# A change to a kernel

A Trainium2 kernel in Tile for eight cores. Each change is traced through the code before it is run; then its result is given, and at the end why.

## The inputs

From the reference program:

~~~python
kernel_name = 'mk_adj_resnorm_d2_adj_128_e95858'
def setup_float32(seed: int = 0):
    np.random.seed(seed)
    _w = jnp.asarray
    def _rec_inputs():
        import jax
        import jax.numpy as jnp
        _gk = jax.random.key(0)
        x = -0.000929 + 1 * jax.random.normal(jax.random.fold_in(_gk, 1), (3327, 128), jnp.float32)
        _w = (1.0 + jnp.arange(3327, dtype=jnp.float32)) ** -0.5
        _w = _w / _w.mean()
        _pij = jnp.clip(0.00480914 * _w[:, None] * _w[None, :], 0.0, 1.0)
        _a = jax.random.uniform(jax.random.fold_in(_gk, 2), (3327, 3327)) < _pij
        _a = jnp.logical_or(_a, jnp.eye(3327, dtype=bool))
        _af = _a.astype(jnp.float32)
        adj = _af
        return x, adj
    x, adj = _rec_inputs()
    def _L0_gnn_setup():
        import jax, jax.numpy as jnp
        import numpy as np
        N = 8192
        D = 128
        EDGE_P = 0.005
        key = jax.random.key(0)
        kx, ka, kb = jax.random.split(key, 3)
        x = jax.random.normal(kx, (N, D), dtype=jnp.float32)
        adj = (jax.random.uniform(ka, (N, N)) < EDGE_P).astype(jnp.float32)
        adj = jnp.maximum(adj, jnp.eye(N, dtype=jnp.float32))
        beta = jax.random.uniform(kb, (1,), dtype=jnp.float32)
        return {'x': x, 'adj': adj, 'beta': beta}
    _L0_gnn_all = _L0_gnn_setup()
    _L0_gnn_in = {k: v for k, v in _L0_gnn_all.items() if k in ('beta', )}
    del _L0_gnn_all
    def _L1_gnn_setup():
        import jax, jax.numpy as jnp
        import numpy as np
        N = 1024
        D = 128
        H = 8
        key = jax.random.key(0)
        ks = jax.random.split(key, 7)
        s = (D * H) ** (-0.5)
        return {'x': jax.random.normal(ks[0], (N, D), dtype=jnp.float32), 'spatial_encoding': jax.random.normal(ks[1], (N, N), dtype=jnp.float32), 'edge_encoding': jax.random.normal(ks[2], (N, N), dtype=jnp.float32), 'Wq': jax.random.normal(ks[3], (D * H, D), dtype=jnp.float32) * s, 'Wk': jax.random.normal(ks[4], (D * H, D), dtype=jnp.float32) * s, 'Wv': jax.random.normal(ks[5], (D * H, D), dtype=jnp.float32) * s, 'Wo': jax.random.normal(ks[6], (D, D * H), dtype=jnp.float32) * s}
    _L1_gnn_all = _L1_gnn_setup()
    _L1_gnn_in = {k: v for k, v in _L1_gnn_all.items() if k in ('Wq', 'Wk', 'Wv', 'Wo', )}
    del _L1_gnn_all
    return {
        "x": x,
        "adj": adj,
        "L0_gnn_beta": _L0_gnn_in["beta"],
        "L1_gnn_Wq": _L1_gnn_in["Wq"],
        "L1_gnn_Wk": _L1_gnn_in["Wk"],
        "L1_gnn_Wv": _L1_gnn_in["Wv"],
        "L1_gnn_Wo": _L1_gnn_in["Wo"],
    }
def setup_inputs():
    return {k: jnp.asarray(v).astype(jnp.bfloat16) for k, v in setup_float32(0).items()}
~~~

## The kernel

This version passes the check below.

~~~python
import concourse.bass as bass
import concourse.tile as tile
from concourse import mybir
from concourse.masks import make_identity
from concourse.kernels.custom_comms.mesh import tile_mesh_allgather_device
N = 3327
NP = 3328
D = 128
H = 8
NT = 26
NBK = 7
BW = 480
WC = [60] * 6 + [56]
XW = NT * 60
HG = 4
GL = 417 * 128
PAD = 144
OTL = PAD + 53376
CH = 416
GROUPS = [list(range(8))]
BF = mybir.dt.bfloat16
F32 = mybir.dt.float32
ACTF = mybir.ActivationFunctionType
ALU = mybir.AluOpType
AX = mybir.AxisListType
PSUM = bass.MemoryType.PSUM
LR = 105
RT = [(0, 104), (104, 104), (208, 104), (312, 105)]
def input_shard_spec():
    return {}
def kernel(tc, ins, outs):
    nc = tc.nc
    x, adj, beta = ins["x"], ins["adj"], ins["L0_gnn_beta"]
    wq, wk, wv, wo = ins["L1_gnn_Wq"], ins["L1_gnn_Wk"], ins["L1_gnn_Wv"], ins["L1_gnn_Wo"]
    out = outs[0]
    pid = nc.partition_id()
    r416 = pid * 416
    r56 = pid * 56
    row_first = (r416 + 3326) % 3327
    row_last = (r416 + 415) % 3327
    off = 128 - pid * 16
    qkv_d = [nc.dram_tensor(n, [H, GL], BF) for n in ("q_scr", "k_scr", "v_scr")]
    ot_d = nc.dram_tensor("o_scr", [H + 1, OTL], F32)
    e_in = [nc.dram_tensor(f"e_own{b}", [128, NT * w], BF) for b, w in enumerate(WC)]
    e_d = [nc.dram_tensor(f"e_all{b}", [8, 128, NT * w], BF) for b, w in enumerate(WC)]
    pools = []
    def mkpool(name, bufs, **kw):
        p = tc.alloc_tile_pool(name=name, bufs=bufs, **kw)
        pools.append(p)
        return p
    persist = mkpool("persist", 1)
    lw = mkpool("lw", 1)
    epool = mkpool("epool", 2)
    qk = mkpool("qk", 2)
    ps_s = mkpool("ps_s", 2, space=PSUM)
    ps_v = mkpool("ps_v", 1, space=PSUM)
    pro = tc.alloc_tile_pool(name="pro", bufs=1)
    ident = persist.tile([128, 128], BF, name="ident")
    x1 = persist.tile([128, 4, D], F32, name="x1")
    woT = persist.tile([128, H, D], BF, name="woT")
    fin = persist.tile([128, 4, D], BF, name="fin")
    mhalf = persist.tile([128, 1], F32, name="mhalf")
    eps_l0 = persist.tile([128, 1], F32, name="eps_l0")
    x_nat = persist.tile([128, NT, D], BF, name="x_nat")
    xT = persist.tile([128, NP], BF, name="xT")
    nb = persist.tile([128, NP], F32, name="nb")
    xl = persist.tile([128, 4, D], BF, name="xl")
    xlT = persist.tile([128, 4, 128], BF, name="xlT")
    nl = persist.tile([128, 4], F32, name="nl")
    beta_bc = persist.tile([128, 1], F32, name="beta_bc")
    wT = [persist.tile([128, H, 128], BF, name=f"wT{i}") for i in range(3)]
    bnext = persist.tile([128, D], F32, name="bnext")
    bsend = persist.tile([128, D], F32, name="bsend")
    def load_rows(dst, src, t, eng):
        if t == 0:
            eng.dma_start(out=dst[0:1], in_=src[bass.ds(row_first, 1), :])
            eng.dma_start(out=dst[1:105], in_=src[bass.ds(r416, 104), :])
        elif t < 3:
            eng.dma_start(out=dst[0:105], in_=src[bass.ds(r416 + (104 * t - 1), 105), :])
        else:
            eng.dma_start(out=dst[0:104], in_=src[bass.ds(r416 + 311, 104), :])
            eng.dma_start(out=dst[104:105], in_=src[bass.ds(row_last, 1), :])
    def ln_a(h, nr):
        st = lw.tile([128, 6], F32, name="ln_st")
        mv = lw.tile([128, 2], F32, name="ln_mv", bufs=2)
        rs = lw.tile([128, 1], F32, name="ln_rs", bufs=2)
        nc.vector.bn_stats(out=st[:nr], in_=h)
        nc.vector.bn_aggr(out=mv[:nr], in_=st[:nr])
        nc.gpsimd.tensor_scalar(out=rs[:nr], in0=mv[:nr, 1:2], scalar1=1e-5, scalar2=None, op0=ALU.add)
        nc.gpsimd.tensor_tensor(out=rs[:nr], in0=rs[:nr], in1=mhalf[:nr], op=ALU.pow)
        return mv, rs
    def ln_b(h, nr, o, ln):
        nc.vector.tensor_scalar(out=o, in0=h, scalar1=ln[0][:nr, 0:1], scalar2=ln[1][:nr], op0=ALU.subtract, op1=ALU.mult)
    def big(name):
        return lw.tile([128, NP], BF, name=name, tag="big", bufs=3)
    def e_rows(b, dst, eng):
        if b < 6:
            eng.dma_start(out=dst[0:60], in_=adj[bass.ds(pid * 60 + BW * b, 60), :])
        else:
            eng.dma_start(out=dst[0:55], in_=adj[bass.ds(r56 + 2880, 55), :])
            eng.dma_start(out=dst[55:56], in_=adj[bass.ds((r56 + 2935) % 3327, 1), :])
    def e_load(b0):
        a = qk.tile([128, NP], BF, name="qT" if b0 == 0 else "kT") if b0 < 4 else big("adj_e")
        nc.gpsimd.memset(a[:, N:NP], 0.0)
        e_rows(b0, a[0:60, 0:N], nc.sync)
        if b0 < 6:
            e_rows(b0 + 1, a[60:120, 0:N], nc.sync)
        return a
    def stile(shape, dt):
        return ps_s.tile(shape, dt, name="s", tag="s")
    def l0_mask(cs, adjt, nr, c0, w):
        md = lw.tile([128, CH], F32, name="madd", bufs=2)
        nc.gpsimd.tensor_scalar(out=md[:nr, 0:w], in0=adjt[:nr, c0:c0 + w], scalar1=1e9, scalar2=-1e9,
                                op0=ALU.mult, op1=ALU.add)
        nc.vector.scalar_tensor_tensor(out=cs[:nr, c0:c0 + w], in0=cs[:nr, c0:c0 + w], scalar=beta_bc[:nr],
                                       in1=md[:nr, 0:w], op0=ALU.mult, op1=ALU.add)
    def l0_softmax(st, nm=8):
        nr = st["nr"]
        mx = lw.tile([128, 1], F32, name="mx")
        nc.vector.tensor_reduce(out=mx[:nr], in_=st["mxs"][:nr, 0:nm], op=ALU.max, axis=AX.X, negate=True)
        pr = big("pr")
        nc.gpsimd.memset(pr[:, N:NP], 0.0)
        sm = lw.tile([128, 1], F32, name="sm")
        nc.scalar.activation(out=pr[:nr, 0:N], in_=st["cs"][:nr, 0:N], func=ACTF.Exp, bias=mx[:nr], scale=1.0,
                             accum_out=sm[:nr])
        st["pr"], st["sm"] = pr, sm
        st["prT"] = lw.tile([128, NT, 106], BF, name="prT")
    def l0_tr(st, t0, n, mk):
        nr, n = st["nr"], min(n, NT - t0)
        p = mk([128, n, 128], BF)
        for k in range(n):
            nc.tensor.transpose(p[:, k, :nr], st["pr"][:nr, (t0 + k) * 128:(t0 + k + 1) * 128], ident[:nr, :nr])
        nc.vector.tensor_copy(out=st["prT"][:, t0:t0 + n, :nr], in_=p[:, 0:n, :nr])
    def l0_pv(st, t, mk, k0, k1):
        nr = st["nr"]
        if k0 == 0:
            st["po"] = mk([128, 128], F32)
        for k in range(k0, k1):
            nc.tensor.matmul(st["po"][:nr], st["prT"][:, k, :nr], x_nat[:, k, :], start=(k == 0), stop=(k == NT - 1))
    def l0_x(st, t):
        nr = st["nr"]
        rv = lw.tile([128, 1], F32, name="rv")
        nc.vector.reciprocal(out=rv[:nr], in_=st["sm"][:nr])
        hh = lw.tile([128, D], F32, name="hh")
        nc.vector.scalar_tensor_tensor(out=hh[:nr], in0=st["po"][:nr], scalar=rv[:nr], in1=xl[:nr, t, :],
                                       op0=ALU.mult, op1=ALU.add)
        st["hh"] = hh
        st["ln"] = ln_a(hh[:nr], nr)
    def l0_y(st, t):
        nr = st["nr"]
        x1b = lw.tile([128, D], BF, name="x1b")
        ln_b(st["hh"][:nr], nr, x1b[:nr], st["ln"])
        ln_b(st["hh"][:nr], nr, x1[:nr, t, :], st["ln"])
        st["x1b"] = x1b
    def l0_x1t(st, mk):
        nr = st["nr"]
        p = mk([128, 128], BF)
        nc.tensor.transpose(p[:, :nr], st["x1b"][:nr], ident[:nr, :nr])
        st["x1T"] = lw.tile([128, 128], BF, name="x1T")
        nc.vector.tensor_copy(out=st["x1T"][:, :nr], in_=p[:, :nr])
    def l0_qkv(st, t, i, k, mk, use_act):
        nr, i0 = st["nr"], RT[t][0]
        q0 = 0 if t == 0 else 1
        p = mk([128, 512], F32)
        nc.tensor.matmul(p[:nr], st["x1T"][:, :nr], wT[i][:].rearrange("c h m -> c (h m)")[:, k * 512:(k + 1) * 512],
                         start=True, stop=True)
        qs = lw.tile([128, 4, 128], BF, name="qs", bufs=6)
        o = qs[:nr].rearrange("p h m -> p (h m)")
        if use_act:
            nc.scalar.copy(out=o, in_=p[:nr])
        else:
            nc.vector.tensor_copy(out=o, in_=p[:nr])
        nc.sync.dma_start(out=qkv_d[i][4 * k:4 * k + 4, (i0 + q0) * 128:(i0 + nr) * 128].rearrange("h (i m) -> i h m", m=128),
                          in_=qs[q0:nr])
    def e_make(b0):
        a = adj_e[b0]
        nbk = 2 if b0 < 6 else 1
        w = WC[b0]
        ech = pro.tile([128, 2 * XW], BF, name="ech", bufs=2)
        ev = ech[:, 0:nbk * NT * w].rearrange("p (b t c) -> p b t c", b=nbk, c=w)
        for t0 in range(0, NT, 8):
            n = min(8, NT - t0)
            tag = "av" if t0 % 16 == 0 else "misc"
            p = ps_v.tile([128, 8, 128], BF, name=tag, tag=tag)
            for k in range(n):
                nc.tensor.transpose(p[:, k, :nbk * w], a[:nbk * w, (t0 + k) * 128:(t0 + k + 1) * 128], ident[:nbk * w, :nbk * w])
            nc.scalar.activation(out=ev[:, :, t0:t0 + n, :].rearrange("p b t c -> p t b c"),
                                 in_=p[:, 0:n, 0:nbk * w].rearrange("p t (b c) -> p t b c", c=w), func=ACTF.Exp, scale=2.0)
        for q in range(nbk):
            if b0 + q > 0:
                nc.scalar.dma_start(out=e_in[b0 + q][:, :], in_=ech[:, q * NT * w:(q + 1) * NT * w])
        return ech
    def e_gather(b):
        tile_mesh_allgather_device(tc, e_d[b][:, :, :], e_in[b][:, :], replica_groups=GROUPS)
    def e_fetch(b):
        e = epool.tile([128, 8 * XW], BF, name="E")
        w = WC[b]
        ev = e[:, 0:8 * NT * w]
        nc.sync.dma_start(out=ev.rearrange("p (r f) -> p r f", r=8), in_=e_d[b][:, :, :].rearrange("r p f -> p r f"))
        return ev.rearrange("p (r t c) -> p t r c", r=8, c=w)
    def misc(shape, dt):
        return ps_v.tile(shape, dt, name="misc", tag="misc")
    def alloc_qk():
        qT = qk.tile([128, NP], BF, name="qT")
        kT = qk.tile([128, NP], BF, name="kT")
        vA = qk.tile([128, NT, 80], BF, name="vA")
        nc.gpsimd.memset(qT[:], 0.0)
        nc.gpsimd.memset(kT[:], 1.0)
        nc.gpsimd.memset(vA[:, :, 64:80], 0.0)
        return {"qT": qT, "kT": kT, "vA": vA}
    def memset_v(h):
        h["vT"] = big("vT")
        nc.gpsimd.memset(h["vT"][:, 0:N], 1.0)
        nc.gpsimd.memset(h["vT"][:, N:NP], 0.0)
    def load_qk(h, hg, engs):
        for i, tl in enumerate((h["qT"], h["kT"], h["vT"])):
            for j in range(4):
                d = hg * 4 + j
                eng = engs[3] if i == 2 and j == 3 else engs[i]
                eng.dma_start(out=tl[32 * j:32 * j + 8, 0:N], in_=qkv_d[i][:, bass.ds(off + d * N, N)])
    def build_v(h, t0, n, mk):
        n = min(n, NT - t0)
        p = mk([128, n, 128], BF)
        for k in range(n):
            nc.tensor.transpose(p[:, k, :], h["vT"][:, (t0 + k) * 128:(t0 + k + 1) * 128], ident[:])
        nc.vector.tensor_copy(out=h["vA"][:, t0:t0 + n, 0:64].rearrange("p a (j c) -> p a j c", c=16),
                              in_=p[:, 0:n, :].rearrange("p a (j c) -> p a j c", c=32)[:, :, :, 0:16])
    prologue = tc.manual_schedule()
    prologue.__enter__()
    nc.scalar.preload_act_table_set("sqrt_and_others")
    nc.vector.memset(x_nat[:, NT - 1, :], 0.0)
    nc.vector.memset(xl[:], 0.0)
    ones_bf = pro.tile([128, 128], BF, name="ones_bf")
    nc.vector.memset(ones_bf[:], 1.0)
    nc.sync.dma_start(out=x_nat[:, 0:13, :], in_=x[0:1664, :].rearrange("(t p) c -> p t c", p=128))
    nc.scalar.dma_start(out=x_nat[:, 13:25, :], in_=x[1664:3200, :].rearrange("(t p) c -> p t c", p=128))
    nc.sync.dma_start(out=x_nat[0:127, 25, :], in_=x[3200:3327, :])
    load_rows(xl[:, 0, :], x, 0, nc.scalar)
    beta_sb = pro.tile([1, 1], BF, name="beta_sb")
    nc.scalar.dma_start(out=beta_sb[:], in_=beta[:].unsqueeze(0))
    make_identity(nc, ident[:])
    adj_e = {0: e_load(0)}
    adj_l0 = big("adj_l0")
    load_rows(adj_l0[:, 0:N], adj, 0, nc.scalar)
    nc.gpsimd.memset(mhalf[:], -0.5)
    nc.gpsimd.memset(eps_l0[:], 1e-7)
    half = pro.tile([128, 1], F32, name="half")
    nc.gpsimd.memset(half[:], 0.5)
    for t in range(1, 4):
        load_rows(xl[:, t, :], x, t, nc.gpsimd)
    adj_e[2] = e_load(2)
    wn = []
    for i, wsrc in enumerate((wq, wk, wv)):
        wt = pro.tile([128, 8, D], BF, name=f"w_nat{i}")
        nc.sync.dma_start(out=wt[:], in_=wsrc[:, :].rearrange("(b p) c -> p b c", p=128))
        wn.append(wt)
    wo_nat = pro.tile([128, 1024], BF, name="wo_nat")
    nc.sync.dma_start(out=wo_nat[:], in_=wo[:, :])
    adj_e[4] = e_load(4)
    md0 = epool.tile([128, 8 * XW], BF, name="E")[:, 0:2 * NP].bitcast(F32)
    for c0 in range(0, N, 3 * CH):
        w3 = min(3 * CH, N - c0)
        nc.gpsimd.tensor_scalar(out=md0[:LR, c0:c0 + w3], in0=adj_l0[:LR, c0:c0 + w3], scalar1=1e9, scalar2=-1e9,
                                op0=ALU.mult, op1=ALU.add)
    xsq = pro.tile([128, NP], BF, name="xsq")
    for t0 in (0, 13):
        p = stile([128, 13, 128], BF)
        for k in range(13):
            nc.tensor.transpose(p[:, k, :], x_nat[:, t0 + k, :], ident[:])
        src = p[:].rearrange("p a b -> p (a b)")
        nc.vector.tensor_copy(out=xT[:, t0 * 128:(t0 + 13) * 128], in_=src)
        nc.scalar.activation(out=xsq[:, t0 * 128:(t0 + 13) * 128], in_=src, func=ACTF.Square)
    nl2 = pro.tile([128, 4], F32, name="nl2")
    sqj = pro.tile([128, 128], F32, name="sqj")
    def local_norms(t0, t1):
        for t in range(t0, t1):
            nc.scalar.activation(out=sqj[:], in_=xl[:, t, :], func=ACTF.Square, accum_out=nl2[:, t:t + 1])
    def local_pow(t0, t1):
        nc.gpsimd.tensor_tensor(out=nl[:, t0:t1], in0=nl2[:, t0:t1], in1=half[:].to_broadcast([128, t1 - t0]), op=ALU.pow)
    def local_t(t0, t1):
        p = misc([128, t1 - t0, 128], BF)
        for t in range(t0, t1):
            nc.tensor.transpose(p[:, t - t0, :], xl[:, t, :], ident[:])
        nc.vector.tensor_copy(out=xlT[:, t0:t1, :], in_=p[:])
    local_norms(0, 1)
    local_pow(0, 1)
    hd = alloc_qk()
    local_t(0, 1)
    for c0 in range(0, NP, 1536):
        w = min(1536, NP - c0)
        p = stile([128, 3, 512], F32)
        for k in range(0, w, 512):
            ww = min(512, w - k)
            nc.tensor.matmul(p[:, k // 512, 0:ww], ones_bf[:], xsq[:, c0 + k:c0 + k + ww], start=True, stop=True)
        nc.scalar.activation(out=nb[:, c0:c0 + w], in_=p[:].rearrange("p a b -> p (a b)")[:, 0:w], func=ACTF.Sqrt)
    nc.scalar.preload_act_table_set("natural_log_exp_and_others")
    pb = misc([128, 1], F32)
    nc.tensor.matmul(pb[:], ones_bf[0:1, :], beta_sb[:], start=True, stop=True)
    nc.vector.tensor_copy(out=beta_bc[:], in_=pb[:])
    nr = LR
    cs0 = lw.tile([128, NP], F32, name="cs")
    st0 = {"nr": LR, "cs": cs0, "mxs": lw.tile([128, 8], F32, name="mxs")}
    for c0 in range(0, N, 3 * CH):
        w3 = min(3 * CH, N - c0)
        nc.scalar.activation(out=cs0[:nr, c0:c0 + w3], in_=nb[:nr, c0:c0 + w3], func=ACTF.Ln, scale=nl[:nr, 0:1], bias=eps_l0[:nr])
        nc.scalar.activation(out=cs0[:nr, c0:c0 + w3], in_=cs0[:nr, c0:c0 + w3], func=ACTF.Exp, scale=-1.0)
    def scores0(ci):
        c0 = ci * 3 * CH
        w3 = min(3 * CH, N - c0)
        p = stile([128, 3, 512], F32)
        for k in range(0, w3, CH):
            ww = min(CH, w3 - k)
            nc.tensor.matmul(p[:nr, k // CH, 0:ww], xlT[:, 0, :nr], xT[:, c0 + k:c0 + k + ww], start=True, stop=True)
        for k in range(0, w3, CH):
            ww = min(CH, w3 - k)
            nc.vector.scalar_tensor_tensor(out=cs0[:nr, c0 + k:c0 + k + ww], in0=p[:nr, k // CH, 0:ww], scalar=beta_bc[:nr],
                                           in1=cs0[:nr, c0 + k:c0 + k + ww], op0=ALU.mult, op1=ALU.mult)
        eng = nc.gpsimd if ci == 1 else nc.vector
        eng.tensor_tensor(out=cs0[:nr, c0:c0 + w3], in0=cs0[:nr, c0:c0 + w3], in1=md0[:nr, c0:c0 + w3], op=ALU.add)
    def max0(ci):
        c0 = ci * 3 * CH
        w3 = min(3 * CH, N - c0)
        nc.vector.tensor_reduce(out=st0["mxs"][:nr, ci:ci + 1], in_=cs0[:nr, c0:c0 + w3], op=ALU.max, axis=AX.X)
    scores0(0)
    scores0(1)
    max0(0)
    own0 = e_make(0)
    e0 = epool.tile([128, 8 * XW], BF, name="E")
    tile_mesh_allgather_device(tc, e0[:].rearrange("p (r f) -> p r f", r=8), own0[:, 0:XW], "R p f -> S p R f",
                               replica_groups=GROUPS)
    e_cur = e0[:].rearrange("p (r t c) -> p t r c", r=8, c=60)
    scores0(2)
    max0(2)
    max0(1)
    local_norms(1, 4)
    e_make(2)
    l0_softmax(st0, 3)
    def weight_t(i, tag):
        p = ps_v.tile([128, 8, 128], BF, name=tag, tag=tag)
        for b in range(8):
            nc.tensor.transpose(p[:, b, :], wn[i][:, b, :], ident[:])
        nc.vector.tensor_copy(out=wT[i][:].rearrange("c h m -> c m h"), in_=p[:].rearrange("c b (q h) -> c (b q) h", h=H))
    weight_t(0, "misc")
    weight_t(1, "av")
    adj_e[6] = e_load(6)
    for t0 in (0, 13):
        l0_tr(st0, t0, 13, stile)
    l0_pv(st0, 0, stile, 0, NT)
    weight_t(2, "misc")
    local_t(1, 4)
    e_make(4)
    l0_x(st0, 0)
    l0_y(st0, 0)
    l0_x1t(st0, stile)
    for k in range(2):
        for i in range(3):
            l0_qkv(st0, 0, i, k, stile, i != 1)
    memset_v(hd)
    load_qk(hd, 0, (nc.sync, nc.scalar, nc.gpsimd, nc.gpsimd))
    e_make(6)
    p = misc([128, 8, 128], BF)
    for h in range(H):
        nc.tensor.transpose(p[:, h, :], wo_nat[:].rearrange("o (m h) -> o h m", h=H)[:, h, :], ident[:])
    nc.vector.tensor_copy(out=woT[:], in_=p[:])
    for t0 in (0, 13):
        build_v(hd, t0, 13, stile)
    e_gather(1)
    local_pow(1, 4)
    nc.sync.dma_start(out=e_d[0][:, :, :].rearrange("r p f -> p r f"), in_=e0[:].rearrange("p (r f) -> p r f", r=8))
    nc.gpsimd.memset(fin[:], 0.0)
    nc.gpsimd.memset(bnext[:], 0.0)
    nc.gpsimd.memset(bsend[:], 0.0)
    zpad = pro.tile([H + 1, PAD], F32, name="zpad")
    nc.gpsimd.memset(zpad[:], 1.0)
    nc.gpsimd.memset(zpad[0:H], 0.0)
    nc.gpsimd.dma_start(out=ot_d[:, 0:PAD], in_=zpad[:])
    nc.gpsimd.dma_start(out=ot_d[:, PAD + 16 * N:OTL], in_=zpad[:])
    heads = {0: hd}
    prologue.__exit__(None, None, None)
    pro.release()
    work = mkpool("work", 5, reuse_waits="tile")
    small = mkpool("small", 1, reuse_waits="tile")
    def finish_tasks(t):
        i0, nr = RT[t]
        st = {}
        def load():
            st["orow"] = small.tile([128, H + 1, 128], F32, name="orow")
            nc.sync.dma_start(out=st["orow"][:nr],
                              in_=ot_d[:, bass.ds(PAD - off + i0 * 128, nr * 128)].rearrange("h (i m) -> i h m", m=128))
        def recip():
            st["rec"] = small.tile([128, 128], F32, name="rec")
            nc.vector.reciprocal(out=st["rec"][:nr], in_=st["orow"][:nr, H, :])
        def norm(h0):
            if h0 == 0:
                st["on"] = small.tile([128, H, 128], BF, name="on")
            nc.vector.tensor_mul(out=st["on"][:nr, h0:h0 + 4], in0=st["orow"][:nr, h0:h0 + 4, :],
                                 in1=st["rec"][:nr].unsqueeze(1).to_broadcast([nr, 4, 128]))
        def trans():
            p = misc([128, 8, 128], BF)
            for h in range(H):
                nc.tensor.transpose(p[:, h, :nr], st["on"][:nr, h, :], ident[:nr, :nr])
            st["oT"] = small.tile([128, H, 128], BF, name="oT")
            nc.vector.tensor_copy(out=st["oT"][:, :, :nr], in_=p[:, :, :nr])
        def proj():
            py = misc([128, D], F32)
            for h in range(H):
                nc.tensor.matmul(py[:nr], st["oT"][:, h, :nr], woT[:, h, :], start=(h == 0), stop=(h == H - 1))
            hh = st["hh"] = small.tile([128, D], F32, name="hh2")
            if t == 0:
                nc.vector.tensor_copy(out=bsend[0:1, :], in_=py[0:1])
            nc.vector.tensor_add(out=hh[:nr], in0=py[:nr], in1=x1[:nr, t, :])
            if t == 3:
                nc.vector.tensor_add(out=hh[:nr], in0=hh[:nr], in1=bnext[:nr])
            st["ln"] = ln_a(hh[:nr], nr)
        def done():
            ln_b(st["hh"][:nr], nr, fin[:nr, t, :], st["ln"])
        def swap():
            bevery = big("bevery")[:].bitcast(F32)[:, 0:8 * D].rearrange("p (r c) -> p r c", r=8)
            tile_mesh_allgather_device(tc, bevery, bsend[:], "R p f -> S p R f", replica_groups=GROUPS)
            nc.gpsimd.dma_start(out=bnext[104:105, :], in_=bevery[0:1, bass.ds((pid + 1) % 8, 1), :])
        tasks = [load, None, None, recip, lambda: norm(0), lambda: norm(4), trans, None, proj, None, done]
        return tasks + [swap] if t == 0 else tasks
    def store_rows(ts):
        nt = len(ts)
        every = big("every")[:, 0:8 * nt * D]
        tile_mesh_allgather_device(tc, every.rearrange("p (r f) -> p r f", r=8),
                                   fin[:, ts[0]:ts[0] + nt, :].rearrange("p a b -> p (a b)"),
                                   "R p f -> S p R f", replica_groups=GROUPS)
        ev = every.rearrange("p (r t c) -> p r t c", r=8, c=D)
        o7 = out[0:2912, :].rearrange("(r i) o -> i r o", i=416)
        for k, t in enumerate(ts):
            i0, nr = RT[t]
            p0 = 1 if t == 0 else 0
            g0 = i0 + p0 - 1
            eng = nc.sync
            eng.dma_start(out=o7[g0:g0 + nr - p0], in_=ev[p0:nr, 0:7, k, :])
            nr7 = nr if t < 3 else 104
            (eng if nt > 1 else nc.scalar).dma_start(out=out[2912 + g0:2912 + g0 + nr7 - p0, :], in_=ev[p0:nr7, 7, k, :])
    scale = float(D) ** -0.5
    def l0_tasks(t):
        st = {"nr": LR}
        nr = st["nr"]
        def begin():
            st["cs"] = lw.tile([128, NP], F32, name="cs")
            st["mxs"] = lw.tile([128, 8], F32, name="mxs")
            st["adj"] = big("adj_bg")
            load_rows(st["adj"][:, 0:N], adj, t, nc.sync)
        def chunk(c):
            c0, w = c * CH, min(CH, N - c * CH)
            def start():
                cs = st["cs"]
                nc.vector.tensor_scalar(out=cs[:nr, c0:c0 + w], in0=nb[:nr, c0:c0 + w], scalar1=nl[:nr, t:t + 1],
                                        scalar2=1e-7, op0=ALU.mult, op1=ALU.add)
            def rcp(q0):
                cs, qw = st["cs"], min(104, w - q0)
                nc.vector.reciprocal(out=cs[:nr, c0 + q0:c0 + q0 + qw], in_=cs[:nr, c0 + q0:c0 + q0 + qw])
            def mult():
                cs = st["cs"]
                p = misc([128, CH], F32)
                nc.tensor.matmul(p[:nr, 0:w], xlT[:, t, :nr], xT[:, c0:c0 + w], start=True, stop=True)
                nc.vector.tensor_mul(out=cs[:nr, c0:c0 + w], in0=p[:nr, 0:w], in1=cs[:nr, c0:c0 + w])
            def mask():
                l0_mask(st["cs"], st["adj"], nr, c0, w)
            def cmax():
                nc.vector.tensor_reduce(out=st["mxs"][:nr, c:c + 1], in_=st["cs"][:nr, c0:c0 + w], op=ALU.max, axis=AX.X)
            return [start] + [lambda q0=q0: rcp(q0) for q0 in range(0, w, 104)] + [mult, mask, cmax]
        tasks = [begin]
        for c in range(8):
            tasks += chunk(c)
        tasks += [lambda: l0_softmax(st), None]
        tasks += [lambda t0=t0: l0_tr(st, t0, 4, misc) for t0 in range(0, NT, 4)]
        tasks += [lambda k0=k0: l0_pv(st, t, misc, k0, min(k0 + 7, NT)) for k0 in range(0, NT, 7)]
        tasks += [lambda: l0_x(st, t), lambda: l0_y(st, t), lambda: l0_x1t(st, misc)]
        tasks += [lambda i=i, k=k: l0_qkv(st, t, i, k, misc, False) for k in range(2) for i in range(3)]
        return tasks
    gs = []
    for t0 in range(0, 24, 3):
        for j in range(4):
            gs.append([(t0 + q, (j + q) % 4) for q in range(3)])
    gs += [[(24, 0), (24, 1), (24, 2)], [(25, 0), (25, 1), (25, 2)], [(24, 3), (25, 3)]]
    NG = len(gs)
    flat = [p for g in gs for p in g]
    first = {j: min(i for i, p in enumerate(flat) if p[1] == j) for j in range(4)}
    final = {j: max(i for i, p in enumerate(flat) if p[1] == j) for j in range(4)}
    units = [(hg, b) for hg in range(HG) for b in range(NBK)]
    pend = []
    def emit_av(item):
        hg, b, pr, pairs, av, base = item
        vA = heads[hg]["vA"]
        for k, (t, j) in enumerate(pairs):
            nc.tensor.matmul(av[32 * j:32 * j + 32, 0:8 * WC[b]], vA[:, t, 16 * j:16 * j + 32], pr[:, k, :],
                             start=(base + k == first[j]), stop=(base + k == final[j]))
        if base + len(pairs) == len(flat):
            osb = small.tile([128, BW], F32, name="osb", bufs=2)
            nw = min(BW, N - b * BW)
            nc.vector.tensor_copy(out=osb[:, 0:nw], in_=av[:, 0:nw])
            for j in range(4):
                c0 = PAD + (hg * 4 + j) * N + b * BW
                (nc.sync if j % 2 else nc.gpsimd).dma_start(out=ot_d[:, c0:c0 + nw], in_=osb[32 * j:32 * j + 9, 0:nw])
    with tc.manual_schedule(engines={mybir.EngineType.PE}):
        bg, gap, gcount = [], 2, 0
        for ui, (hg, b) in enumerate(units):
            w = 8 * WC[b]
            if b == 0:
                fl = finish_tasks(hg - 1) if hg > 0 else []
                if hg == 3:
                    bg = [None, None] + [f for f in fl for f in (f, None)] + [None, lambda: store_rows([0, 1, 2])]
                else:
                    bg = l0_tasks(hg + 1)
                    if fl:
                        bg = bg[:4] + fl + bg[4:]
                bg = [None, None] + bg
            e_next = None
            if hg == 0 and b + 2 < NBK:
                e_gather(b + 2)
            av = ps_v.tile([128, 512], F32, name="av")
            h = heads[hg]
            base = 0
            for gi, pairs in enumerate(gs):
                n = len(pairs)
                if gi == 2 and ui + 1 < len(units):
                    e_next = e_fetch(units[ui + 1][1])
                s = stile([128, 3, 512], F32)
                for k, (t, j) in enumerate(pairs):
                    nc.tensor.matmul(s[:, k, 0:w], h["kT"][32 * j:32 * j + 9, t * 128:(t + 1) * 128],
                                     h["qT"][32 * j:32 * j + 9, b * BW:b * BW + w], start=True, stop=True)
                pe = work.tile([128, 3, BW], BF, name="pe", bufs=3)
                nc.scalar.activation(out=pe[:, 0:n, 0:w], in_=s[:, 0:n, 0:w], func=ACTF.Exp, scale=scale)
                pm = work.tile([128, 3, BW], BF, name="pm")
                ts = [t for t, _ in pairs]
                def cut(tl):
                    return tl[:, 0:n, 0:w].rearrange("p t (r c) -> p t r c", r=8)
                if ts[0] == ts[-1]:
                    ev = e_cur[:, ts[0]].unsqueeze(1).to_broadcast([128, n, 8, w // 8])
                else:
                    ev = e_cur[:, ts[0]:ts[0] + n]
                nc.vector.tensor_mul(out=cut(pm), in0=cut(pe), in1=ev)
                pend.append((hg, b, pm[:, :, 0:w], pairs, av, base))
                base += n
                gcount += 1
                if gcount % 2 == 0:
                    while len(pend) > 2:
                        emit_av(pend.pop(0))
                elif bg:
                    task = bg.pop(0)
                    if task:
                        task()
                if hg + 1 < HG and b == NBK - 1:
                    assert not bg, (hg, len(bg))
                    if gi == 0:
                        heads[hg + 1] = alloc_qk()
                        memset_v(heads[hg + 1])
                        load_qk(heads[hg + 1], hg + 1, (nc.sync, nc.gpsimd, nc.sync, nc.gpsimd))
                    elif gi >= 18 and gi % 2 == 0 and (gi - 18) // 2 * 4 < NT:
                        build_v(heads[hg + 1], (gi - 18) // 2 * 4, 4, misc)
            e_cur = e_next
        while pend:
            emit_av(pend.pop(0))
        for f in finish_tasks(3):
            if f:
                f()
    store_rows([3])
    for pool in reversed(pools):
        pool.release()
~~~

## The check

Each version is built for the chip and then run in the instruction-level simulator with its race detector on. The run must end, and the outputs must be finite and agree with the reference within bounds. A version can fail by a data race, a semaphore race, a deadlock, NaN or inf, wrong values, a read of memory that it has not written, or a refusal by the build. The simulator fills memory that was never written with NaN and refuses most reads of bytes that still belong to an earlier tile. Tile gives a tile its slot at its first write; tiles of one tag take their slots in the order in which the code first writes them, while other ready work may be reordered; a deadlock over slots is found when the kernel is built. The race detector takes semaphore waits and drains, with what follows from them, as order. Queue order serves between TensorE's matmuls and transposes, except in the row-tile case below; on another engine it does not order a compute instruction's write after an earlier compute instruction's read, whatever the distance. It also counts as data races, when nothing orders them, two engines on one PSUM bank and 32-partition quadrant, reads included; two matmuls from different row tiles of one tiling mode into one bank and quadrant; and two Pool instructions in which different Q7 cores both read or both write the same 16 partitions, the cores being counted from each operand's start partition. A wait on an engine's compute instruction covers its earlier compute instructions. Most reads of SBUF or PSUM bytes last written under another tensor's name are refused, padding included.

## Change 1, to the kernel above

~~~diff
--- before.py
+++ after.py
@@ -67,6 +67,7 @@
     xl = persist.tile([128, 4, D], BF, name="xl")
     xlT = persist.tile([128, 4, 128], BF, name="xlT")
     nl = persist.tile([128, 4], F32, name="nl")
+    nl_bg = persist.tile([128, 4], F32, name="nl_bg")
     beta_bc = persist.tile([128, 1], F32, name="beta_bc")
     wT = [persist.tile([128, H, 128], BF, name=f"wT{i}") for i in range(3)]
     bnext = persist.tile([128, D], F32, name="bnext")
@@ -80,6 +81,11 @@
         else:
             eng.dma_start(out=dst[0:104], in_=src[bass.ds(r416 + 311, 104), :])
             eng.dma_start(out=dst[104:105], in_=src[bass.ds(row_last, 1), :])
+    deferred = [False]
+    def later(f):
+        if deferred[0]:
+            return f
+        f()
     def ln_a(h, nr):
         st = lw.tile([128, 6], F32, name="ln_st")
         mv = lw.tile([128, 2], F32, name="ln_mv", bufs=2)
@@ -100,7 +106,7 @@
             eng.dma_start(out=dst[0:55], in_=adj[bass.ds(r56 + 2880, 55), :])
             eng.dma_start(out=dst[55:56], in_=adj[bass.ds((r56 + 2935) % 3327, 1), :])
     def e_load(b0):
-        a = qk.tile([128, NP], BF, name="qT" if b0 == 0 else "kT") if b0 < 4 else big("adj_e")
+        a = qk.tile([128, NP], BF, name="qT" if b0 == 0 else "kT") if b0 < 4 else big("adj_e") if b0 == 6 else pro.tile([128, NP], BF, name="xsq", tag="xsq")
         nc.gpsimd.memset(a[:, N:NP], 0.0)
         e_rows(b0, a[0:60, 0:N], nc.sync)
         if b0 < 6:
@@ -108,21 +114,28 @@
         return a
     def stile(shape, dt):
         return ps_s.tile(shape, dt, name="s", tag="s")
-    def l0_mask(cs, adjt, nr, c0, w):
+    def l0_mask_a(adjt, nr, c0, w):
         md = lw.tile([128, CH], F32, name="madd", bufs=2)
         nc.gpsimd.tensor_scalar(out=md[:nr, 0:w], in0=adjt[:nr, c0:c0 + w], scalar1=1e9, scalar2=-1e9,
                                 op0=ALU.mult, op1=ALU.add)
+        return md
+    def l0_mask_b(cs, md, nr, c0, w):
         nc.vector.scalar_tensor_tensor(out=cs[:nr, c0:c0 + w], in0=cs[:nr, c0:c0 + w], scalar=beta_bc[:nr],
                                        in1=md[:nr, 0:w], op0=ALU.mult, op1=ALU.add)
-    def l0_softmax(st, nm=8):
+    def l0_softmax(st, nm=8, parts=1):
         nr = st["nr"]
         mx = lw.tile([128, 1], F32, name="mx")
         nc.vector.tensor_reduce(out=mx[:nr], in_=st["mxs"][:nr, 0:nm], op=ALU.max, axis=AX.X, negate=True)
         pr = big("pr")
         nc.gpsimd.memset(pr[:, N:NP], 0.0)
-        sm = lw.tile([128, 1], F32, name="sm")
-        nc.scalar.activation(out=pr[:nr, 0:N], in_=st["cs"][:nr, 0:N], func=ACTF.Exp, bias=mx[:nr], scale=1.0,
-                             accum_out=sm[:nr])
+        sm = lw.tile([128, 2], F32, name="sm")
+        cuts = [0, N] if parts == 1 else [0, 13 * 128, N]
+        for k in range(parts):
+            c0, c1 = cuts[k], cuts[k + 1]
+            nc.scalar.activation(out=pr[:nr, c0:c1], in_=st["cs"][:nr, c0:c1], func=ACTF.Exp, bias=mx[:nr], scale=1.0,
+                                 accum_out=sm[:nr, k:k + 1])
+        if parts == 2:
+            nc.vector.tensor_add(out=sm[:nr, 0:1], in0=sm[:nr, 0:1], in1=sm[:nr, 1:2])
         st["pr"], st["sm"] = pr, sm
         st["prT"] = lw.tile([128, NT, 106], BF, name="prT")
     def l0_tr(st, t0, n, mk):
@@ -130,7 +143,7 @@
         p = mk([128, n, 128], BF)
         for k in range(n):
             nc.tensor.transpose(p[:, k, :nr], st["pr"][:nr, (t0 + k) * 128:(t0 + k + 1) * 128], ident[:nr, :nr])
-        nc.vector.tensor_copy(out=st["prT"][:, t0:t0 + n, :nr], in_=p[:, 0:n, :nr])
+        return later(lambda: nc.vector.tensor_copy(out=st["prT"][:, t0:t0 + n, :nr], in_=p[:, 0:n, :nr]))
     def l0_pv(st, t, mk, k0, k1):
         nr = st["nr"]
         if k0 == 0:
@@ -140,7 +153,7 @@
     def l0_x(st, t):
         nr = st["nr"]
         rv = lw.tile([128, 1], F32, name="rv")
-        nc.vector.reciprocal(out=rv[:nr], in_=st["sm"][:nr])
+        nc.vector.reciprocal(out=rv[:nr], in_=st["sm"][:nr, 0:1])
         hh = lw.tile([128, D], F32, name="hh")
         nc.vector.scalar_tensor_tensor(out=hh[:nr], in0=st["po"][:nr], scalar=rv[:nr], in1=xl[:nr, t, :],
                                        op0=ALU.mult, op1=ALU.add)
@@ -157,21 +170,23 @@
         p = mk([128, 128], BF)
         nc.tensor.transpose(p[:, :nr], st["x1b"][:nr], ident[:nr, :nr])
         st["x1T"] = lw.tile([128, 128], BF, name="x1T")
-        nc.vector.tensor_copy(out=st["x1T"][:, :nr], in_=p[:, :nr])
+        return later(lambda: nc.vector.tensor_copy(out=st["x1T"][:, :nr], in_=p[:, :nr]))
     def l0_qkv(st, t, i, k, mk, use_act):
         nr, i0 = st["nr"], RT[t][0]
         q0 = 0 if t == 0 else 1
         p = mk([128, 512], F32)
         nc.tensor.matmul(p[:nr], st["x1T"][:, :nr], wT[i][:].rearrange("c h m -> c (h m)")[:, k * 512:(k + 1) * 512],
                          start=True, stop=True)
-        qs = lw.tile([128, 4, 128], BF, name="qs", bufs=6)
-        o = qs[:nr].rearrange("p h m -> p (h m)")
-        if use_act:
-            nc.scalar.copy(out=o, in_=p[:nr])
-        else:
-            nc.vector.tensor_copy(out=o, in_=p[:nr])
-        nc.sync.dma_start(out=qkv_d[i][4 * k:4 * k + 4, (i0 + q0) * 128:(i0 + nr) * 128].rearrange("h (i m) -> i h m", m=128),
-                          in_=qs[q0:nr])
+        def out():
+            qs = lw.tile([128, 4, 128], BF, name="qs", bufs=6)
+            o = qs[:nr].rearrange("p h m -> p (h m)")
+            if use_act:
+                nc.scalar.copy(out=o, in_=p[:nr])
+            else:
+                nc.vector.tensor_copy(out=o, in_=p[:nr])
+            nc.sync.dma_start(out=qkv_d[i][4 * k:4 * k + 4, (i0 + q0) * 128:(i0 + nr) * 128].rearrange("h (i m) -> i h m", m=128),
+                              in_=qs[q0:nr])
+        return later(out)
     def e_make(b0):
         a = adj_e[b0]
         nbk = 2 if b0 < 6 else 1
@@ -223,8 +238,8 @@
         p = mk([128, n, 128], BF)
         for k in range(n):
             nc.tensor.transpose(p[:, k, :], h["vT"][:, (t0 + k) * 128:(t0 + k + 1) * 128], ident[:])
-        nc.vector.tensor_copy(out=h["vA"][:, t0:t0 + n, 0:64].rearrange("p a (j c) -> p a j c", c=16),
-                              in_=p[:, 0:n, :].rearrange("p a (j c) -> p a j c", c=32)[:, :, :, 0:16])
+        return later(lambda: nc.vector.tensor_copy(out=h["vA"][:, t0:t0 + n, 0:64].rearrange("p a (j c) -> p a j c", c=16),
+                                                   in_=p[:, 0:n, :].rearrange("p a (j c) -> p a j c", c=32)[:, :, :, 0:16]))
     prologue = tc.manual_schedule()
     prologue.__enter__()
     nc.scalar.preload_act_table_set("sqrt_and_others")
@@ -244,7 +259,7 @@
     load_rows(adj_l0[:, 0:N], adj, 0, nc.scalar)
     nc.gpsimd.memset(mhalf[:], -0.5)
     nc.gpsimd.memset(eps_l0[:], 1e-7)
-    half = pro.tile([128, 1], F32, name="half")
+    half = persist.tile([128, 1], F32, name="half")
     nc.gpsimd.memset(half[:], 0.5)
     for t in range(1, 4):
         load_rows(xl[:, t, :], x, t, nc.gpsimd)
@@ -256,13 +271,12 @@
         wn.append(wt)
     wo_nat = pro.tile([128, 1024], BF, name="wo_nat")
     nc.sync.dma_start(out=wo_nat[:], in_=wo[:, :])
-    adj_e[4] = e_load(4)
     md0 = epool.tile([128, 8 * XW], BF, name="E")[:, 0:2 * NP].bitcast(F32)
     for c0 in range(0, N, 3 * CH):
         w3 = min(3 * CH, N - c0)
         nc.gpsimd.tensor_scalar(out=md0[:LR, c0:c0 + w3], in0=adj_l0[:LR, c0:c0 + w3], scalar1=1e9, scalar2=-1e9,
                                 op0=ALU.mult, op1=ALU.add)
-    xsq = pro.tile([128, NP], BF, name="xsq")
+    xsq = pro.tile([128, NP], BF, name="xsq", tag="xsq")
     for t0 in (0, 13):
         p = stile([128, 13, 128], BF)
         for k in range(13):
@@ -270,7 +284,7 @@
         src = p[:].rearrange("p a b -> p (a b)")
         nc.vector.tensor_copy(out=xT[:, t0 * 128:(t0 + 13) * 128], in_=src)
         nc.scalar.activation(out=xsq[:, t0 * 128:(t0 + 13) * 128], in_=src, func=ACTF.Square)
-    nl2 = pro.tile([128, 4], F32, name="nl2")
+    nl2 = persist.tile([128, 4], F32, name="nl2")
     sqj = pro.tile([128, 128], F32, name="sqj")
     def local_norms(t0, t1):
         for t in range(t0, t1):
@@ -285,6 +299,14 @@
     local_norms(0, 1)
     local_pow(0, 1)
     hd = alloc_qk()
+    nc.gpsimd.memset(fin[:], 0.0)
+    nc.gpsimd.memset(bnext[:], 0.0)
+    nc.gpsimd.memset(bsend[:], 0.0)
+    zpad = pro.tile([H + 1, PAD], F32, name="zpad")
+    nc.gpsimd.memset(zpad[:], 1.0)
+    nc.gpsimd.memset(zpad[0:H], 0.0)
+    nc.gpsimd.dma_start(out=ot_d[:, 0:PAD], in_=zpad[:])
+    nc.gpsimd.dma_start(out=ot_d[:, PAD + 16 * N:OTL], in_=zpad[:])
     local_t(0, 1)
     for c0 in range(0, NP, 1536):
         w = min(1536, NP - c0)
@@ -294,6 +316,7 @@
             nc.tensor.matmul(p[:, k // 512, 0:ww], ones_bf[:], xsq[:, c0 + k:c0 + k + ww], start=True, stop=True)
         nc.scalar.activation(out=nb[:, c0:c0 + w], in_=p[:].rearrange("p a b -> p (a b)")[:, 0:w], func=ACTF.Sqrt)
     nc.scalar.preload_act_table_set("natural_log_exp_and_others")
+    adj_e[4] = e_load(4)
     pb = misc([128, 1], F32)
     nc.tensor.matmul(pb[:], ones_bf[0:1, :], beta_sb[:], start=True, stop=True)
     nc.vector.tensor_copy(out=beta_bc[:], in_=pb[:])
@@ -334,29 +357,31 @@
     max0(1)
     local_norms(1, 4)
     e_make(2)
-    l0_softmax(st0, 3)
-    def weight_t(i, tag):
+    l0_softmax(st0, 3, 2)
+    def weight_t(i, tag, copy):
         p = ps_v.tile([128, 8, 128], BF, name=tag, tag=tag)
         for b in range(8):
             nc.tensor.transpose(p[:, b, :], wn[i][:, b, :], ident[:])
-        nc.vector.tensor_copy(out=wT[i][:].rearrange("c h m -> c m h"), in_=p[:].rearrange("c b (q h) -> c (b q) h", h=H))
-    weight_t(0, "misc")
-    weight_t(1, "av")
+        copy(out=wT[i][:].rearrange("c h m -> c m h"), in_=p[:].rearrange("c b (q h) -> c (b q) h", h=H))
     adj_e[6] = e_load(6)
+    weight_t(0, "misc", nc.vector.tensor_copy)
+    weight_t(1, "av", nc.vector.tensor_copy)
     for t0 in (0, 13):
         l0_tr(st0, t0, 13, stile)
+    weight_t(2, "misc", nc.scalar.copy)
     l0_pv(st0, 0, stile, 0, NT)
-    weight_t(2, "misc")
-    local_t(1, 4)
-    e_make(4)
     l0_x(st0, 0)
     l0_y(st0, 0)
     l0_x1t(st0, stile)
+    mks = [stile, stile, misc, lambda sh, dt: ps_v.tile(sh, dt, name="av", tag="av")]
     for k in range(2):
         for i in range(3):
-            l0_qkv(st0, 0, i, k, stile, i != 1)
+            l0_qkv(st0, 0, i, k, mks[(3 * k + i) % 4], i != 1)
+    local_t(1, 4)
+    local_pow(1, 4)
     memset_v(hd)
     load_qk(hd, 0, (nc.sync, nc.scalar, nc.gpsimd, nc.gpsimd))
+    e_make(4)
     e_make(6)
     p = misc([128, 8, 128], BF)
     for h in range(H):
@@ -364,17 +389,8 @@
     nc.vector.tensor_copy(out=woT[:], in_=p[:])
     for t0 in (0, 13):
         build_v(hd, t0, 13, stile)
+    nc.vector.tensor_copy(out=nl_bg[:], in_=nl[:])
     e_gather(1)
-    local_pow(1, 4)
-    nc.sync.dma_start(out=e_d[0][:, :, :].rearrange("r p f -> p r f"), in_=e0[:].rearrange("p (r f) -> p r f", r=8))
-    nc.gpsimd.memset(fin[:], 0.0)
-    nc.gpsimd.memset(bnext[:], 0.0)
-    nc.gpsimd.memset(bsend[:], 0.0)
-    zpad = pro.tile([H + 1, PAD], F32, name="zpad")
-    nc.gpsimd.memset(zpad[:], 1.0)
-    nc.gpsimd.memset(zpad[0:H], 0.0)
-    nc.gpsimd.dma_start(out=ot_d[:, 0:PAD], in_=zpad[:])
-    nc.gpsimd.dma_start(out=ot_d[:, PAD + 16 * N:OTL], in_=zpad[:])
     heads = {0: hd}
     prologue.__exit__(None, None, None)
     pro.release()
@@ -400,25 +416,27 @@
             for h in range(H):
                 nc.tensor.transpose(p[:, h, :nr], st["on"][:nr, h, :], ident[:nr, :nr])
             st["oT"] = small.tile([128, H, 128], BF, name="oT")
-            nc.vector.tensor_copy(out=st["oT"][:, :, :nr], in_=p[:, :, :nr])
+            return later(lambda: nc.vector.tensor_copy(out=st["oT"][:, :, :nr], in_=p[:, :, :nr]))
         def proj():
             py = misc([128, D], F32)
             for h in range(H):
                 nc.tensor.matmul(py[:nr], st["oT"][:, h, :nr], woT[:, h, :], start=(h == 0), stop=(h == H - 1))
-            hh = st["hh"] = small.tile([128, D], F32, name="hh2")
-            if t == 0:
-                nc.vector.tensor_copy(out=bsend[0:1, :], in_=py[0:1])
-            nc.vector.tensor_add(out=hh[:nr], in0=py[:nr], in1=x1[:nr, t, :])
-            if t == 3:
-                nc.vector.tensor_add(out=hh[:nr], in0=hh[:nr], in1=bnext[:nr])
-            st["ln"] = ln_a(hh[:nr], nr)
+            def add():
+                hh = st["hh"] = small.tile([128, D], F32, name="hh2")
+                if t == 0:
+                    nc.vector.tensor_copy(out=bsend[0:1, :], in_=py[0:1])
+                nc.vector.tensor_add(out=hh[:nr], in0=py[:nr], in1=x1[:nr, t, :])
+                st["ln"] = ln_a(hh[:nr], nr)
+            return later(add)
         def done():
             ln_b(st["hh"][:nr], nr, fin[:nr, t, :], st["ln"])
         def swap():
             bevery = big("bevery")[:].bitcast(F32)[:, 0:8 * D].rearrange("p (r c) -> p r c", r=8)
             tile_mesh_allgather_device(tc, bevery, bsend[:], "R p f -> S p R f", replica_groups=GROUPS)
             nc.gpsimd.dma_start(out=bnext[104:105, :], in_=bevery[0:1, bass.ds((pid + 1) % 8, 1), :])
-        tasks = [load, None, None, recip, lambda: norm(0), lambda: norm(4), trans, None, proj, None, done]
+        if t == 3:
+            nc.vector.tensor_add(out=x1[:nr, 3, :], in0=x1[:nr, 3, :], in1=bnext[:nr])
+        tasks = [load, None, None, recip, lambda: norm(0), lambda: norm(4), trans, proj, None, done]
         return tasks + [swap] if t == 0 else tasks
     def store_rows(ts):
         nt = len(ts)
@@ -449,18 +467,20 @@
             c0, w = c * CH, min(CH, N - c * CH)
             def start():
                 cs = st["cs"]
-                nc.vector.tensor_scalar(out=cs[:nr, c0:c0 + w], in0=nb[:nr, c0:c0 + w], scalar1=nl[:nr, t:t + 1],
+                nc.vector.tensor_scalar(out=cs[:nr, c0:c0 + w], in0=nb[:nr, c0:c0 + w], scalar1=nl_bg[:nr, t:t + 1],
                                         scalar2=1e-7, op0=ALU.mult, op1=ALU.add)
             def rcp(q0):
                 cs, qw = st["cs"], min(104, w - q0)
+                if q0 == 0:
+                    st["md"] = l0_mask_a(st["adj"], nr, c0, w)
                 nc.vector.reciprocal(out=cs[:nr, c0 + q0:c0 + q0 + qw], in_=cs[:nr, c0 + q0:c0 + q0 + qw])
             def mult():
                 cs = st["cs"]
                 p = misc([128, CH], F32)
                 nc.tensor.matmul(p[:nr, 0:w], xlT[:, t, :nr], xT[:, c0:c0 + w], start=True, stop=True)
-                nc.vector.tensor_mul(out=cs[:nr, c0:c0 + w], in0=p[:nr, 0:w], in1=cs[:nr, c0:c0 + w])
+                return lambda: nc.vector.tensor_mul(out=cs[:nr, c0:c0 + w], in0=p[:nr, 0:w], in1=cs[:nr, c0:c0 + w])
             def mask():
-                l0_mask(st["cs"], st["adj"], nr, c0, w)
+                l0_mask_b(st["cs"], st["md"], nr, c0, w)
             def cmax():
                 nc.vector.tensor_reduce(out=st["mxs"][:nr, c:c + 1], in_=st["cs"][:nr, c0:c0 + w], op=ALU.max, axis=AX.X)
             return [start] + [lambda q0=q0: rcp(q0) for q0 in range(0, w, 104)] + [mult, mask, cmax]
@@ -472,7 +492,7 @@
         tasks += [lambda k0=k0: l0_pv(st, t, misc, k0, min(k0 + 7, NT)) for k0 in range(0, NT, 7)]
         tasks += [lambda: l0_x(st, t), lambda: l0_y(st, t), lambda: l0_x1t(st, misc)]
         tasks += [lambda i=i, k=k: l0_qkv(st, t, i, k, misc, False) for k in range(2) for i in range(3)]
-        return tasks
+        return tasks + [None]
     gs = []
     for t0 in range(0, 24, 3):
         for j in range(4):
@@ -497,7 +517,17 @@
             for j in range(4):
                 c0 = PAD + (hg * 4 + j) * N + b * BW
                 (nc.sync if j % 2 else nc.gpsimd).dma_start(out=ot_d[:, c0:c0 + nw], in_=osb[32 * j:32 * j + 9, 0:nw])
-    with tc.manual_schedule(engines={mybir.EngineType.PE}):
+    deferred[0] = True
+    with tc.manual_schedule(engines={mybir.EngineType.PE, mybir.EngineType.DVE}):
+        held = []
+        def run(task):
+            todo = held[:]
+            held.clear()
+            for f in todo:
+                f()
+            r = task() if task else None
+            if r:
+                held.append(r)
         bg, gap, gcount = [], 2, 0
         for ui, (hg, b) in enumerate(units):
             w = 8 * WC[b]
@@ -542,9 +572,7 @@
                     while len(pend) > 2:
                         emit_av(pend.pop(0))
                 elif bg:
-                    task = bg.pop(0)
-                    if task:
-                        task()
+                    run(bg.pop(0))
                 if hg + 1 < HG and b == NBK - 1:
                     assert not bg, (hg, len(bg))
                     if gi == 0:
@@ -552,10 +580,15 @@
                         memset_v(heads[hg + 1])
                         load_qk(heads[hg + 1], hg + 1, (nc.sync, nc.gpsimd, nc.sync, nc.gpsimd))
                     elif gi >= 18 and gi % 2 == 0 and (gi - 18) // 2 * 4 < NT:
-                        build_v(heads[hg + 1], (gi - 18) // 2 * 4, 4, misc)
+                        run(lambda: build_v(heads[hg + 1], (gi - 18) // 2 * 4, 4, misc))
+                    elif gi == 32:
+                        run(None)
+                if ui == 0 and gi == 20:
+                    nc.sync.dma_start(out=e_d[0][:, :, :].rearrange("r p f -> p r f"), in_=e0[:].rearrange("p (r f) -> p r f", r=8))
             e_cur = e_next
         while pend:
             emit_av(pend.pop(0))
+        deferred[0] = False
         for f in finish_tasks(3):
             if f:
                 f()
~~~

### Trace

1. Hunks in order.
   - `nl_bg` joins persist; `later` and `deferred` are added.
   - `e_load(4)` moves from tag `big` to `pro` tag `xsq`, and is issued after the norm matmuls.
   - `l0_mask` splits into a Pool half and a DVE half.
   - `l0_softmax` gains `parts`, and `sm` becomes [128,2].
   - PSUM evacuations in `l0_tr`, `l0_x1t`, `l0_qkv`, `build_v`, `trans`, `proj` and `mult` may be deferred.
   - `half` and `nl2` move to persist; `fin`/`bnext`/`bsend`/`zpad` fills move earlier.
   - Prologue order changes: `weight_t` takes a copy function, `mks` spreads qkv over `s`, `misc` and `av`, and `e_make(4)` moves later.
   - The `e_d[0]` store moves to `ui == 0 and gi == 20`.
   - `bnext` is added to `x1` instead of `hh`.
   - DVE joins the manual schedule; `run` and `held` flush deferred work.

2. Tag `xsq`, one slot. First tile: written by the two Square activations and read by the matmuls over `xsq`. Second tile: `e_load(4)`, now after `nc.scalar.preload_act_table_set("natural_log_exp_and_others")`, so its first write (the Pool memset of columns 3327..3327) follows all seven norm matmuls in code. Could Pool in order block those matmuls? They need `ones_bf` (DVE memset), x_nat and ACT's Square; nothing they need sits behind that memset on Pool. `e_make(4)` reads `a[:120, 0:3328]`: rows 0:60 and 60:120 come from `e_rows(4)` and `e_rows(5)`, column 3327 from the memset. All bytes are written under the new tile.

3. Tag `big`, three slots: adj_l0, pr, adj_e6, vT. The fourth tile waits for adj_l0, last read by the `md0` loop early on Pool. For `hg` 0 to 2 the later order is adj_bg, (bevery), pr, vT, each with an earlier one already dead.

4. Softmax in two parts. `cuts = [0, 1664, 3327]`; the ACT accumulators land in `sm` columns 0 and 1, then a DVE add folds column 1 into 0. With `parts=1` only column 0 is written, and `l0_x` reads `sm[:nr, 0:1]`, so column 1 is never read unwritten. Column 3327 of `pr` is still memset.

5. Prologue PSUM: `s` is 2 × 3 banks, `av` and `misc` one each, eight in all. Sequence: `weight_t(0)` misc, `weight_t(1)` av, two `l0_tr` on `s`, `weight_t(2)` misc after the copy of `weight_t(0)`, `po` on the freed `s`. Then `mks[(3*k+i)%4]` gives s, s, misc, av, s, s; each earlier tile has its evacuation earlier in code, because `deferred[0]` is False and `later` runs at once. `local_t(1,4)` on misc follows. ACT reading PSUM for `weight_t(2)` is legal, and `wT[2]` precedes its use at i=2.

6. Does `nl_bg` read unwritten bytes? Column 0 comes from `local_pow(0, 1)`, columns 1..3 from `local_pow(1, 4)`, now before `tensor_copy(out=nl_bg[:], in_=nl[:])`. `local_norms(1, 4)` stays earlier. `xl` was memset, so all 128 partitions of `nl2` are written.

7. Space in the main phase, bytes per partition, 32-byte padding: persist 41,440; lw 49,600; epool 49,920; qk 34,944; work 23,040; small 13,568. The sum is 212,512 against about 212,800. The growth is 96 bytes (`nl_bg`, `half`, `nl2`); `sm` stays in its padding. About 300 bytes remain. With `pro` in place of work and small: 175,904 + 28,704 = 204,608. Any scratch of the allgather helper is not printed, but the printed tiles fit.

8. Deferred work and the single `misc` slot. Does a new misc tile ever precede the reader of the old one? `run` empties `held` before calling the task.
   - Chunk: `mult` leaves the multiply held; the next pop runs it, then `mask`.
   - `l0_tr` at t0=24: the next task `l0_pv(0..7)` first emits the prT copy, then allocates `po`.
   - `po` lives through four `l0_pv` tasks to `l0_x`, with no other misc user between; `fl` sits at `bg[:4]`, before the first `mult`.
   - `trans` then `proj`: the oT copy goes first. `proj` then None emits `add`, so `done` finds `st["ln"]`.
   - The last qkv is flushed by `tasks + [None]`.

   `build_v` runs at gi 18, 20 … 30; at gi 32, (14)//2*4 = 28 fails `< NT`, so `run(None)` flushes the seventh copy before the next unit reads vA.

9. Task count. Each l0 list is 1 + 64 + 2 + 7 + 4 + 3 + 6 + 1 = 88; two Nones make 90; `fl` adds 11 for t=0. That is 101, against 105 odd `gcount` values in the 210 groups of units 0..5. The assert holds, and `load_qk` for the next group follows every qkv store in code.

10. DVE in code order: can it wait on later DVE or PE work? Multiply for `pm` needs `s` and `pe`, emitted before it. The `osb` copy follows the final av matmul, and the next unit's av write follows that copy. `recip` waits for `load`, which needs the previous group's `ot_d` stores; `load` is the 7th pop, near group 13, after the lag of two or three pending groups has flushed. `rcp` at q0=0 issues the Pool mask into `madd` (two slots), consumed by the later `mask`. Code order serves as a valid serial order for both queues.

11. Moved `e_d[0]` store. At ui 0, gi 20, e0 is live; its slot is next wanted by `e_fetch` at ui 1, gi 2, later in code, so the release includes this DMA. The first read of `e_d[0]` is at ui 6, gi 2. Both lie in code order, with the same kind of DRAM dependency as qkv_d.

12. `bnext`: `if t == 3` executes only in the final `finish_tasks(3)` call. `x1[:,3]` was written in group 2, `bnext` by `swap` in group 1, rows 0..103 being zero from the memset. The sum is only reassociated, in fp32. `deferred[0] = False` precedes that call, so `trans` and `proj` evacuate at once.

13. Moved fills: `zpad` memsets precede its DMAs, and `ot_d` pads do not overlap data columns. `bsend` and `fin` are memset well before their writers.

14. No fault stands. The riskiest access is the reuse of `misc` under deferred readers, closed by `todo = held[:]` running before `task()`; next is the margin of about 300 bytes, then an unseen DVE need of the allgather helper. The forecast is a pass.

Verdict before the run: it passes the check (chance of passing: 83 in 100).

### Result

The version passed the check.

## Why change 1 passed

A near version read memory that it had not written, or went out of bounds:

~~~text
concourse.bass_interp.WorkerFailure: Worker process crashed during simulation: 1 (exit code 1), 2 (exit code 1), 3 (exit code 1), 4 (exit code 1), 5 (exit code 1), 6 (exit code 1), 7 (exit code 1), 8 (exit code 1)
Worker 1 raised RuntimeError: Attempt to read data for sbuf tensor x1_123 (id: 7) accessed memory that's partially uninitialized
(The other workers' errors are in this exception's `raised`, and on stderr.)
~~~

From that version to this one:

~~~diff
--- before.py
+++ after.py
@@ -436,5 +436,5 @@
             nc.gpsimd.dma_start(out=bnext[104:105, :], in_=bevery[0:1, bass.ds((pid + 1) % 8, 1), :])
         if t == 3:
-            nc.vector.tensor_add(out=x1[:, 3, :], in0=x1[:, 3, :], in1=bnext[:])
+            nc.vector.tensor_add(out=x1[:nr, 3, :], in0=x1[:nr, 3, :], in1=bnext[:nr])
         tasks = [load, None, None, recip, lambda: norm(0), lambda: norm(4), trans, proj, None, done]
         return tasks + [swap] if t == 0 else tasks
~~~

The easiest place to break was the add that moved from `hh` to `x1`. `x1` is a [128, 4, D] tile with no memset. Its only producer before that add is `ln_b(st["hh"][:nr], nr, x1[:nr, t, :], st["ln"])`, and `nr` is 105 there (`LR`), so rows 105 to 127 are unwritten when the add reads. The passing line, `nc.vector.tensor_add(out=x1[:nr, 3, :], in0=x1[:nr, 3, :], in1=bnext[:nr])`, takes `nr` from `RT[3] = (312, 105)` and reads exactly the rows 0 to 104 that were written.

The near version read `x1[:, 3, :]`, all 128 rows, and the message names that tensor: `x1_123` "partially uninitialized". `bnext` was no problem either way, since `nc.gpsimd.memset(bnext[:], 0.0)` fills it whole. The deciding rule is the stated check: a VectorE add may not read memory never written.

Timing also holds. `if t == 3` runs when `finish_tasks(3)` is called, after the loop, so the writers of `x1[:nr, 3, :]` (background of `hg` 2) and of `bnext` (`swap`, background of `hg` 1) stand earlier in code. `proj` then reads only `x1[:nr, t, :]`, so on a chip (not run) the near version's extra rows would likely have reached no output.

The trace in hindsight. The forecast was right, but the trace did not examine the row range that made the near version fail. Step 12 covered the right add, its time and its values. Its words "`x1[:,3]` was written in group 2" are false: only `x1[:nr, 3, :]`, 105 of 128 rows, was written. Step 10, "`load` is the 7th pop", holds for `hg` 1 and 2; for `hg` 3 four None entries precede it, so it is the 5th, still after the earlier group's stores. The byte sum (212,512, leaving about 300) and the task counts (88, 90, 101 against 105) recount correctly. The pass settles the doubts left in steps 7 and 14: the build found space, and the allgather helper caused no failure under DVE's manual schedule. The helper's own lines are not printed.

To carry over. When an add is moved onto a persistent tile that was never memset, compare its partition range with the range its producer wrote: here `x1[:nr]` with 105 rows, not the tile's 128.
